# Ordering of the second-layernorm transposes against their PSUM evacuation in a hand-synchronised gated attention and quantised-FFN kernel

A Trainium2 kernel in raw Bass, reviewed for correctness before it was run.

## The reference

~~~python
import numpy as np
import jax
import jax.numpy as jnp
def _softmax(x, axis=-1):
    return jax.nn.softmax(x, axis=axis)
def _gelu(x):
    return jax.nn.gelu(x, approximate=True)
def _silu(x):
    return jax.nn.silu(x)
def _sigmoid(x):
    return jax.nn.sigmoid(x)
def _layernorm(x, axis=-1, eps=1e-05):
    m = jnp.mean(x, axis=axis, keepdims=True)
    v = jnp.var(x, axis=axis, keepdims=True)
    return (x - m) / jnp.sqrt(v + eps)
def _scatter_add(tgt, idx, src, axis=0):
    return tgt.at[idx].add(src)
def _segment_sum(src, seg, n):
    return jax.ops.segment_sum(src, seg, n)
kernel_name = 'mk_flamingo_gated_d1_seqx_r4_978543'
def setup_inputs(seed: int=0):
    np.random.seed(seed)
    _w = jnp.asarray
    def _rec_inputs():
        import jax
        import jax.numpy as jnp
        _rk = jax.random.key(seed)
        x = 7.22e-05 + 1 * jax.random.normal(jax.random.fold_in(_rk, 1), (8, 256, 256), jnp.float32)
        _lenS = 256 - jax.random.randint(jax.random.fold_in(_rk, 7), (8,), 0, max(1, 256 // 4) + 1, jnp.int32)
        _lenS2 = 256 - jax.random.randint(jax.random.fold_in(_rk, 8), (8,), 0, max(1, 256 // 4) + 1, jnp.int32)
        _ctx_1024P = jax.random.normal(jax.random.fold_in(_rk, 11), (8, 16, 256), jnp.float32)
        _ctx_1024c = jax.random.dirichlet(jax.random.fold_in(_rk, 511), 0.3 * jnp.ones((16,), jnp.float32), (8, 256))
        _ctx_1024t = jnp.einsum('bsk,bkd->bsd', _ctx_1024c, _ctx_1024P)
        _ctx_1024t = _ctx_1024t * jax.lax.rsqrt(jnp.mean(jnp.square(_ctx_1024t)) + 1e-12) * 0.953939
        ctx_1024 = 4.13588e-05 + 0.999923 * (_ctx_1024t + 0.3 * jax.random.normal(jax.random.fold_in(_rk, 611), (8, 256, 256), jnp.float32))
        _g = jax.random.normal(jax.random.fold_in(_rk, 9001), (2, 1), jnp.float32)
        _g = jnp.sign(_g) * jnp.maximum(jnp.abs(_g), 1.0) + (_g == 0) * 1.0
        g_xattn = _g[0]
        g_ffn = _g[1]
        return (x, ctx_1024, g_xattn, g_ffn)
    x, ctx_1024, g_xattn, g_ffn = _rec_inputs()
    def _L0_xattn_setup():
        import jax, jax.numpy as jnp
        import numpy as np
        SEQD, EMBD, HEAD = (512, 256, 256)
        BATCH = 4
        key = jax.random.key(seed)
        ks = jax.random.split(key, 6)
        q = jax.random.normal(ks[0], (BATCH, SEQD, EMBD), dtype=jnp.float32)
        k = jax.random.normal(ks[1], (BATCH, SEQD, EMBD), dtype=jnp.float32)
        v = jax.random.normal(ks[2], (BATCH, SEQD, EMBD), dtype=jnp.float32)
        s = 1.0 / np.sqrt(EMBD)
        Wq = jax.random.uniform(ks[3], (HEAD, EMBD), jnp.float32, -s, s)
        Wk = jax.random.uniform(ks[4], (HEAD, EMBD), jnp.float32, -s, s)
        Wv = jax.random.uniform(ks[5], (HEAD, EMBD), jnp.float32, -s, s)
        return {'q': q, 'k': k, 'v': v, 'Wq': Wq, 'Wk': Wk, 'Wv': Wv}
    _L0_xattn_all = _L0_xattn_setup()
    _L0_xattn_in = {k: v for k, v in _L0_xattn_all.items() if k in ('Wq', 'Wk', 'Wv')}
    del _L0_xattn_all
    def _L0_ffn_setup():
        import jax, jax.numpy as jnp
        import numpy as np
        QMAX = 127.0
        def _ste_round(v):
            return v + jax.lax.stop_gradient(jnp.round(v) - v)
        def _act_fake_quant(x, clip_factor):
            scale = jax.nn.sigmoid(clip_factor) * jnp.max(jnp.abs(x)) / QMAX
            return jnp.clip(_ste_round(x / scale), -QMAX - 1.0, QMAX) * scale
        def _weight_fake_quant(w):
            scale = jnp.max(jnp.abs(w), axis=1, keepdims=True) / QMAX
            return jnp.clip(_ste_round(w / scale), -QMAX - 1.0, QMAX) * scale
        key = jax.random.key(seed)
        k1, k2, k3, k4 = jax.random.split(key, 4)
        B, S, H, I = (8, 2048, 256, 704)
        return {'x': jax.random.normal(k1, (B, S, H), dtype=jnp.float32), 'clip_x': jnp.full((1,), 4.0, dtype=jnp.float32), 'clip_down': jnp.full((1,), 4.0, dtype=jnp.float32), 'w_gate': jax.random.normal(k2, (I, H), dtype=jnp.float32) * 0.02, 'w_up': jax.random.normal(k3, (I, H), dtype=jnp.float32) * 0.02, 'w_down': jax.random.normal(k4, (H, I), dtype=jnp.float32) * 0.02}
    _L0_ffn_all = _L0_ffn_setup()
    _L0_ffn_in = {k: v for k, v in _L0_ffn_all.items() if k in ('clip_x', 'clip_down', 'w_gate', 'w_up', 'w_down')}
    del _L0_ffn_all
    return {'x': x, 'ctx_1024': ctx_1024, 'g_xattn': g_xattn, 'g_ffn': g_ffn, 'L0_xattn_Wq': _L0_xattn_in['Wq'], 'L0_xattn_Wk': _L0_xattn_in['Wk'], 'L0_xattn_Wv': _L0_xattn_in['Wv'], 'L0_ffn_clip_x': _L0_ffn_in['clip_x'], 'L0_ffn_clip_down': _L0_ffn_in['clip_down'], 'L0_ffn_w_gate': _L0_ffn_in['w_gate'], 'L0_ffn_w_up': _L0_ffn_in['w_up'], 'L0_ffn_w_down': _L0_ffn_in['w_down']}
def reference(x, ctx_1024, g_xattn, g_ffn, L0_xattn_Wq, L0_xattn_Wk, L0_xattn_Wv, L0_ffn_clip_x, L0_ffn_clip_down, L0_ffn_w_gate, L0_ffn_w_up, L0_ffn_w_down):
    import jax
    import jax.numpy as jnp
    def _L0_xattn_ref(q, k, v, Wq, Wk, Wv):
        import jax, jax.numpy as jnp
        import numpy as np
        SEQD, EMBD, HEAD = (512, 256, 256)
        BATCH = 4
        seqd = q.shape[1]
        qh = jnp.einsum('bse,he->bsh', q, Wq)
        kh = jnp.einsum('bse,he->bsh', k, Wk)
        vh = jnp.einsum('bse,he->bsh', v, Wv)
        scores = jnp.einsum('bqh,bkh->bqk', qh, kh) / jnp.sqrt(jnp.float32(HEAD))
        causal = jnp.tril(jnp.ones((seqd, seqd), dtype=bool))
        scores = jnp.where(causal, scores, -jnp.inf)
        probs = jax.nn.softmax(scores, axis=1)
        return jnp.einsum('bqk,bkh->bqh', probs, vh)
    def _L0_ffn_ref(x, clip_x, clip_down, w_gate, w_up, w_down):
        import jax, jax.numpy as jnp
        import numpy as np
        QMAX = 127.0
        def _ste_round(v):
            return v + jax.lax.stop_gradient(jnp.round(v) - v)
        def _act_fake_quant(x, clip_factor):
            scale = jax.nn.sigmoid(clip_factor) * jnp.max(jnp.abs(x)) / QMAX
            return jnp.clip(_ste_round(x / scale), -QMAX - 1.0, QMAX) * scale
        def _weight_fake_quant(w):
            scale = jnp.max(jnp.abs(w), axis=1, keepdims=True) / QMAX
            return jnp.clip(_ste_round(w / scale), -QMAX - 1.0, QMAX) * scale
        xq = _act_fake_quant(x, clip_x[0])
        gate = jnp.einsum('bsh,ih->bsi', xq, _weight_fake_quant(w_gate))
        up = jnp.einsum('bsh,ih->bsi', xq, _weight_fake_quant(w_up))
        h = _act_fake_quant(jax.nn.silu(gate) * up, clip_down[0])
        return jnp.einsum('bsi,hi->bsh', h, _weight_fake_quant(w_down))
    x = x + jnp.tanh(g_xattn[0]) * _L0_xattn_ref(_layernorm(x, axis=-1), ctx_1024, ctx_1024, L0_xattn_Wq, L0_xattn_Wk, L0_xattn_Wv)
    x = x + jnp.tanh(g_ffn[0]) * _L0_ffn_ref(_layernorm(x, axis=-1), L0_ffn_clip_x, L0_ffn_clip_down, L0_ffn_w_gate, L0_ffn_w_up, L0_ffn_w_down)
    return x
_drawn_inputs = setup_inputs
def setup_inputs(seed=0):
    import zlib
    import numpy as np
    out = dict(_drawn_inputs(seed))
    spreads = {}
    factors = {}
    for name, (base, spread) in spreads.items():
        noise = np.random.default_rng([zlib.crc32(name.encode()), seed]).standard_normal(out[name].shape)
        drawn = base * np.exp(spread * noise) if base else spread * noise
        out[name] = jnp.asarray(drawn.astype(out[name].dtype))
    for name, factor in factors.items():
        out[name] = (out[name] * factor).astype(out[name].dtype)
    return out
~~~

## The kernel before

This version failed with a data race:

~~~text
PsumBankConflict: PSUM bank conflict (core 0): PE WRITE(ps) and the earlier Activation READ(ps) both use PSUM bank 6, partitions 0-31, and nothing orders them: the earlier instruction is Activation instruction #90 and engine PE is only synchronized with Activation instructions through #86. Two engines may not access one 2048-byte PSUM bank within the same 32-partition quadrant at the same time, reads included and whether or not their bytes overlap (here partitions 0-127 on Activation and 0-127 on PE): the bank is one single-ported RAM per partition and the hardware does not arbitrate. On trn2 the NEFF runs to completion and NRT reports TRAINIUM_NC_ERROR_TYPE_PSUM_COLLISION (NRT_EXEC_COMPLETED_WITH_ERR, code 1004), a colliding read can return corrupted data and a colliding Activation or DVE write is mostly dropped; measured for every pairing of a PE write, an Activation read or write and a DVE read or write in one block, clean across quadrants and across banks. Order the two with a semaphore wait, or put them on different banks. (neuron-cc's scheduler fences such pairs, in a pass concourse does not run; Tile serializes the accesses to each PSUM bank.)
Prior Instruction I-829 : ACT TensorCopy wait:S[tr2_done]>=7 out=[dt.float32@xn2T_set+1536:[[4096, 128], [2048, 2], [1, 256]]] in=[dt.float32@ps_set+3072:[[4096, 128], [1, 512]]]  update:S[xn2T_ready]++1
[cut]
~~~

~~~python
from contextlib import ExitStack
import concourse.bass as bass
from concourse import mybir
P = 128
F32 = mybir.dt.float32
BF16 = mybir.dt.bfloat16
I16 = mybir.dt.int16
ALU = mybir.AluOpType
ACT = mybir.ActivationFunctionType
AX = mybir.AxisListType
QMAX = 127.0
LN_EPS = 1e-5
MASKED = -1e30
def at_least(engine, sem, value):
    if not isinstance(value, int) or value > 0:
        engine.wait_ge(sem, value)
def wait_alone(engine, sem, value, met):
    if not isinstance(value, int):
        engine.wait_ge(*met)
    engine.wait_ge(sem, value)
def gated_block(nc, x, ctx_in, g_xattn, g_ffn, Wq, Wk, Wv, clip_x, clip_down, w_gate, w_up, w_down, out):
    B, S, D = x.shape
    I = w_gate.shape[0]
    KT = D // P
    QT = S // P
    NT = B * QT
    HALF = B * S // 2
    CH = 512
    FULL = I // P
    REST = I - FULL * P
    SLOTS = FULL + 1
    assert S == 256 and D == 256 and REST == P // 2 and B % 2 == 0 and HALF == 2 * CH
    SCORE_SCALE = float(D) ** -0.5
    x_tiles = x.rearrange("b (t p) d -> p (b t) d", p=P)
    ctx_tiles = ctx_in.rearrange("b (t p) d -> p (b t) d", p=P)
    out_tiles = out.rearrange("b (t p) d -> p (b t) d", p=P).rearrange("p (s c) d -> p s c d", s=2)
    with ExitStack() as stack:
        def sb(name, shape, dt=F32):
            return stack.enter_context(nc.sbuf_tensor(name, shape, dt))
        def sem(name):
            return stack.enter_context(nc.semaphore(name))
        xs = sb("xs", [P, NT, D])
        ctx_nat = [sb(f"ctx_nat{p}", [P, QT, D]) for p in range(2)]
        wq_sb = sb("wq_sb", [P, KT, D])
        wk_sb = sb("wk_sb", [P, KT, D])
        wv_sb = sb("wv_sb", [P, KT, D])
        wgu = sb("wgu", [P, SLOTS, 2, D])
        wd = sb("wd", [P, KT, SLOTS * P])
        scalars = sb("scalars", [P, 4])
        tanh_g = sb("tanh_g", [P, 2])
        exp_clip = sb("exp_clip", [P, 2])
        one_exp = sb("one_exp", [P, 2])
        sig_clip = sb("sig_clip", [P, 2])
        clip_scale = sb("clip_scale", [P, 2])
        ident = sb("ident", [P, P])
        ident_bf = sb("ident_bf", [P, P], BF16)
        causal = sb("causal", [P, P], BF16)
        ones = sb("ones", [P, P])
        minus_half = sb("minus_half", [P, QT])
        a_sb = sb("a_sb", [P, KT, D])
        wvT = sb("wvT", [P, KT, D])
        bn1 = sb("bn1", [P, QT, 6])
        bn2 = sb("bn2", [P, QT, 6])
        mv1 = [sb(f"mv1_{p}", [P, QT, 2]) for p in range(2)]
        mv2 = [sb(f"mv2_{p}", [P, QT, 2]) for p in range(2)]
        var1 = [sb(f"var1_{p}", [P, QT]) for p in range(2)]
        var2 = [sb(f"var2_{p}", [P, QT]) for p in range(2)]
        rstd1 = [sb(f"rstd1_{p}", [P, QT]) for p in range(2)]
        rstd2 = [sb(f"rstd2_{p}", [P, QT]) for p in range(2)]
        xn = [sb(f"xn{p}", [P, QT, D]) for p in range(2)]
        xnT = [sb(f"xnT{p}", [P, KT, S]) for p in range(2)]
        ctxT = [sb(f"ctxT{p}", [P, KT, S]) for p in range(2)]
        uT = [sb(f"uT{p}", [P, KT, S]) for p in range(2)]
        neg_max = [sb(f"neg_max{p}", [P, QT]) for p in range(2)]
        row_sum = [sb(f"row_sum{p}", [P, QT]) for p in range(2)]
        inv_sum = [sb(f"inv_sum{p}", [P, QT]) for p in range(2)]
        probs0 = [sb(f"probs0_{p}", [P, S]) for p in range(2)]
        probs1 = [sb(f"probs1_{p}", [P, P]) for p in range(2)]
        vh = [sb(f"vh{p}", [P, QT, D]) for p in range(2)]
        xn2 = [sb(f"xn2_{p}", [P, QT, D]) for p in range(2)]
        xn2T = sb("xn2T", [P, KT, B * S])
        xmax = sb("xmax", [P, B])
        wmax = sb("wmax", [P, SLOTS, 2])
        wscale = sb("wscale", [P, SLOTS, 2])
        winv = sb("winv", [P, SLOTS, 2])
        wgu_i16 = sb("wgu_i16", [P, 2, 2, D], I16)
        wgu_q = sb("wgu_q", [P, SLOTS, 2, D], BF16)
        wdmax = sb("wdmax", [P, KT])
        wdscale = sb("wdscale", [P, KT])
        wdinv = sb("wdinv", [P, KT])
        wd_i16 = sb("wd_i16", [P, KT, SLOTS * P], I16)
        wd_q = sb("wd_q", [P, KT, SLOTS * P], BF16)
        wguT = sb("wguT", [P, SLOTS, 2, KT, P], BF16)
        wdT = sb("wdT", [P, SLOTS, D], BF16)
        wd_diag = sb("wd_diag", [P, KT, P])
        wd_row = sb("wd_row", [P, D])
        col_max = sb("col_max", [P, 2])
        one_max = sb("one_max", [1, 2])
        act_scale = sb("act_scale", [P, 2])
        act_inv = sb("act_inv", [P, 2])
        gu_scale = sb("gu_scale", [P, SLOTS, 2])
        xq_i16 = sb("xq_i16", [P, KT, B * S], I16)
        xq = sb("xq", [P, KT, B * S], BF16)
        silu = [sb(f"silu{p}", [P, HALF]) for p in range(2)]
        unit_scale = [sb(f"unit_scale{p}", [P, 1]) for p in range(2)]
        hid = sb("hid", [P, 2 * FULL + 1, HALF])
        hmax = sb("hmax", [P, 2 * FULL + 1])
        out_scale = sb("out_scale", [P, D])
        hq_i16 = [sb(f"hq_i16_{p}", [P, 2 * FULL + 1, P], I16) for p in range(2)]
        hq = [sb(f"hq{p}", [P, 2 * FULL + 1, P], BF16) for p in range(2)]
        ffn = [sb(f"ffn{p}", [P, 2, D]) for p in range(2)]
        res = [sb(f"res{p}", [P, 2, D]) for p in range(2)]
        ps = stack.enter_context(nc.psum_tensor("ps", [P, 8, CH], F32))
        XT, CT, U, SC, VH, OUT, X2T, MISC = range(8)
        def bank(n):
            return ps[:, n, :]
        def bank2(n):
            return ps[:, n, :].rearrange("p (t d) -> p t d", t=2)
        qkv_in = sem("qkv_in")
        scalars_in = sem("scalars_in")
        x_in = [sem(f"x_in{p}") for p in range(2)]
        c_in = [sem(f"c_in{p}") for p in range(2)]
        wgu_in = sem("wgu_in")
        wd_in = sem("wd_in")
        zeroed = sem("zeroed")
        consts = sem("consts")
        tanh_done = sem("tanh_done")
        exp_clip_done = sem("exp_clip_done")
        clip_step = sem("clip_step")
        wv_tr = sem("wv_tr")
        a_mm = sem("a_mm")
        wvT_ready = sem("wvT_ready")
        a_ready = sem("a_ready")
        bn1_done = sem("bn1_done")
        mv1_done = sem("mv1_done")
        var1_done = sem("var1_done")
        rstd1_done = sem("rstd1_done")
        xn_ready = sem("xn_ready")
        tr_done = sem("tr_done")
        xnT_ready = sem("xnT_ready")
        ctxT_ready = sem("ctxT_ready")
        u_done = sem("u_done")
        uT_ready = sem("uT_ready")
        scores_done = sem("scores_done")
        max_done = sem("max_done")
        exp_done = sem("exp_done")
        inv_sum_done = sem("inv_sum_done")
        vh_done = sem("vh_done")
        vh_ready = sem("vh_ready")
        attn_done = sem("attn_done")
        x1_done = sem("x1_done")
        bn2_done = sem("bn2_done")
        mv2_done = sem("mv2_done")
        var2_done = sem("var2_done")
        rstd2_done = sem("rstd2_done")
        xn2_ready = sem("xn2_ready")
        tr2_done = sem("tr2_done")
        xn2T_ready = sem("xn2T_ready")
        xmax_done = sem("xmax_done")
        wmax_done = sem("wmax_done")
        wscale_done = sem("wscale_done")
        winv_done = sem("winv_done")
        wint_done = sem("wint_done")
        wgu_q_done = [sem(f"wgu_q_done{p}") for p in range(2)]
        wdmax_done = sem("wdmax_done")
        wdscale_done = sem("wdscale_done")
        wdinv_done = sem("wdinv_done")
        wdint_done = sem("wdint_done")
        wd_q_done = sem("wd_q_done")
        wgu_tr = sem("wgu_tr")
        wguT_ready = sem("wguT_ready")
        wd_tr = sem("wd_tr")
        wdT_ready = sem("wdT_ready")
        wd_diag_done = sem("wd_diag_done")
        wd_row_mm = sem("wd_row_mm")
        wd_row_ready = sem("wd_row_ready")
        col_max_done = sem("col_max_done")
        max_turned = sem("max_turned")
        one_max_done = sem("one_max_done")
        max_spread = sem("max_spread")
        act_scale_done = sem("act_scale_done")
        act_inv_done = sem("act_inv_done")
        gu_scale_done = sem("gu_scale_done")
        xq_int_done = [sem(f"xq_int_done{p}") for p in range(2)]
        xq_ready = sem("xq_ready")
        gate_done = sem("gate_done")
        up_done = sem("up_done")
        silu_done = sem("silu_done")
        unit_scale_done = sem("unit_scale_done")
        hid_done = sem("hid_done")
        hmax_done = sem("hmax_done")
        out_scale_done = sem("out_scale_done")
        hq_int_act = sem("hq_int_act")
        hq_int_dve = sem("hq_int_dve")
        hq_ready = sem("hq_ready")
        down_done = sem("down_done")
        ffn_done = sem("ffn_done")
        res_done = sem("res_done")
        stored = [sem(f"stored{p}") for p in range(2)]
        block = stack.enter_context(nc.Block())
        @block.sync
        def _(sp):
            def load_x(b, j, p):
                at_least(sp, x_in[p], 16 * j)
                sp.dma_start(xs[:, bass.ds(QT * b, QT), :], x_tiles[:, bass.ds(QT * b, QT), :]).then_inc(x_in[p], 16)
            def load_ctx(b, j, p):
                at_least(sp, tr_done, b - 1)
                sp.dma_start(ctx_nat[p][:], ctx_tiles[:, bass.ds(QT * b, QT), :]).then_inc(c_in[p], 16)
            load_x(0, 0, 0)
            sp.dma_start(wk_sb[:], Wk.rearrange("(t p) d -> p t d", p=P)).then_inc(qkv_in, 16)
            load_ctx(0, 0, 0)
            load_x(1, 0, 1)
            load_ctx(1, 0, 1)
            for n, w in enumerate((w_gate, w_up)):
                sp.dma_start(wgu[:, 0:FULL, n, :],
                             w[0:FULL * P, :].rearrange("(t p) d -> p t d", p=P)).then_inc(wgu_in, 16)
                for q in range(2):
                    sp.dma_start(wgu[q * REST:(q + 1) * REST, FULL, n, :], w[FULL * P:I, :]).then_inc(wgu_in, 16)
            with sp.Fori(1, B // 2) as j:
                for p in range(2):
                    load_x(2 * j + p, j, p)
                    load_ctx(2 * j + p, j, p)
            wd_rows = w_down.rearrange("(t p) i -> p t i", p=P)
            sp.dma_start(wd[:, :, 0:I], wd_rows).then_inc(wd_in, 16)
            sp.dma_start(wd[:, :, I:SLOTS * P], wd_rows[:, :, FULL * P:I]).then_inc(wd_in, 16)
            def store(c, k, p):
                sp.wait_ge(res_done, c + 1)
                sp.dma_start(out_tiles[:, :, bass.ds(c, 1), :].rearrange("p s c d -> p s (c d)"),
                             res[p][:]).then_inc(stored[p], 16)
            with sp.Fori(0, 4) as k:
                for p in range(2):
                    store(2 * k + p, k, p)
            for p in range(2):
                sp.wait_ge(stored[p], 16 * 4)
        @block.gpsimd
        def _(pool):
            nc.gpsimd.memset(ident[:], 0.0).then_inc(zeroed, 1)
            nc.gpsimd.memset(causal[:], 0.0).then_inc(zeroed, 1)
            nc.gpsimd.memset(minus_half[:], -0.5).then_inc(consts, 1)
            nc.gpsimd.memset(ones[:], 1.0).then_inc(consts, 1)
            pool.wait_ge(zeroed, 2)
            nc.gpsimd.affine_select(out=ident[:], in_=ident[:], compare_op=ALU.not_equal, fill=1.0, base=0,
                                    pattern=[[-1, P]], channel_multiplier=1).then_inc(consts, 1)
            nc.gpsimd.affine_select(out=causal[:], in_=causal[:], compare_op=ALU.is_ge, fill=MASKED, base=0,
                                    pattern=[[1, P]], channel_multiplier=-1).then_inc(consts, 1)
            pool.wait_ge(consts, 4)
            nc.gpsimd.tensor_copy(ident_bf[:], ident[:]).then_inc(consts, 1)
            def rstd(b, p, var_done, var, dst, done):
                pool.wait_ge(var_done, b + 1)
                nc.gpsimd.tensor_tensor(dst[p][:], var[p][:], minus_half[:], ALU.pow).then_inc(done, 1)
            def weight_ints(s, p):
                pool.wait_ge(wint_done, s + 1)
                nc.gpsimd.tensor_copy(wgu_q[:, bass.ds(s, 1), :, :].rearrange("p s n d -> p (s n d)"),
                                      wgu_i16[:, p, :, :].rearrange("p n d -> p (n d)")).then_inc(wgu_q_done[p], 1)
            rstd(0, 0, var1_done, var1, rstd1, rstd1_done)
            rstd(1, 1, var1_done, var1, rstd1, rstd1_done)
            with pool.Fori(0, B // 2 - 1) as j:
                for p in range(2):
                    b = 2 * j + p
                    rstd(b + 2, p, var1_done, var1, rstd1, rstd1_done)
                    rstd(b, p, var2_done, var2, rstd2, rstd2_done)
                    weight_ints(b, p)
            rstd(B - 2, 0, var2_done, var2, rstd2, rstd2_done)
            pool.wait_ge(wdint_done, KT)
            nc.gpsimd.tensor_copy(wd_q[:], wd_i16[:]).then_inc(wd_q_done, 1)
            rstd(B - 1, 1, var2_done, var2, rstd2, rstd2_done)
            def add_residual(c, k, p):
                pool.wait_ge(ffn_done, c + 1)
                at_least(pool, stored[p], 16 * k)
                x1 = xs[:].rearrange("p (s c) d -> p s c d", s=2)[:, :, bass.ds(c, 1), :]
                nc.gpsimd.tensor_tensor(res[p][:], ffn[p][:], x1.rearrange("p s c d -> p s (c d)"),
                                        ALU.add).then_inc(res_done, 1)
            for p in range(2):
                add_residual(p, 0, p)
            with pool.Fori(1, 4) as k:
                for p in range(2):
                    add_residual(2 * k + p, k, p)
        @block.tensor
        def _(pe):
            def transposes(b, j, p):
                pe.wait_ge(xn_ready, b + 1)
                at_least(pe, xnT_ready, b)
                for e in range(KT):
                    for t in range(QT):
                        nc.tensor.transpose(bank2(XT)[:, e, t * P:(t + 1) * P], xn[p][:, t, e * P:(e + 1) * P],
                                            ident[:])
                pe.wait_ge(c_in[p], 16 * (j + 1))
                at_least(pe, ctxT_ready, b)
                for e in range(KT):
                    for t in range(QT):
                        last = nc.tensor.transpose(bank2(CT)[:, e, t * P:(t + 1) * P],
                                                   ctx_nat[p][:, t, e * P:(e + 1) * P], ident[:])
                last.then_inc(tr_done, 1)
            def project_queries(b, p):
                pe.wait_ge(xnT_ready, b + 1)
                at_least(pe, uT_ready, b)
                for f in range(KT):
                    for e in range(KT):
                        last = nc.tensor.matmul(bank2(U)[:, f, :], a_sb[:, e, f * P:(f + 1) * P], xnT[p][:, e, :],
                                                start=(e == 0), stop=(e == KT - 1))
                last.then_inc(u_done, 1)
            def scores(b, p):
                pe.wait_ge(uT_ready, b + 1)
                pe.wait_ge(ctxT_ready, b + 1)
                at_least(pe, exp_done, b)
                for k, (c0, n) in enumerate(((0, S), (S, P))):
                    for f in range(KT):
                        nc.tensor.matmul(bank(SC)[:, c0:c0 + n], ctxT[p][:, f, k * P:(k + 1) * P],
                                         uT[p][:, f, k * P:S], start=(f == 0), stop=False)
                    last = nc.tensor.matmul(bank(SC)[:, c0:c0 + P], ident_bf[:], causal[:], start=False, stop=True)
                last.then_inc(scores_done, 1)
            def values(b, p):
                pe.wait_ge(ctxT_ready, b + 1)
                at_least(pe, vh_ready, b)
                for k in range(QT):
                    for e in range(KT):
                        last = nc.tensor.matmul(bank2(VH)[:, k, :], ctxT[p][:, e, k * P:(k + 1) * P], wvT[:, e, :],
                                                start=(e == 0), stop=(e == KT - 1))
                last.then_inc(vh_done, 1)
            def attend(b, p):
                pe.wait_ge(exp_done, b + 1)
                pe.wait_ge(vh_ready, b + 1)
                nc.tensor.matmul(bank2(OUT)[:, 0, :], probs0[p][:, 0:P], vh[p][:, 0, :], start=True, stop=True)
                nc.tensor.matmul(bank2(OUT)[:, 1, :], probs0[p][:, P:S], vh[p][:, 0, :], start=True, stop=False)
                nc.tensor.matmul(bank2(OUT)[:, 1, :], probs1[p][:], vh[p][:, 1, :], start=False,
                                 stop=True).then_inc(attn_done, 1)
            def transposes2(b, p):
                pe.wait_ge(xn2_ready, b + 1)
                for e in range(KT):
                    for t in range(QT):
                        last = nc.tensor.transpose(bank2(X2T)[:, e, t * P:(t + 1) * P],
                                                   xn2[p][:, t, e * P:(e + 1) * P], ident[:])
                last.then_inc(tr2_done, 1)
            pe.wait_ge(consts, 5)
            pe.wait_ge(qkv_in, 16 * 3)
            for h in range(KT):
                for e in range(KT):
                    last = nc.tensor.transpose(bank2(MISC)[:, e, h * P:(h + 1) * P], wv_sb[:, h, e * P:(e + 1) * P],
                                               ident[:])
            last.then_inc(wv_tr, 1)
            for e in range(KT):
                for h in range(KT):
                    last = nc.tensor.matmul(bank2(U)[:, e, :], wq_sb[:, h, e * P:(e + 1) * P], wk_sb[:, h, :],
                                            start=(h == 0), stop=(h == KT - 1))
            last.then_inc(a_mm, 1)
            transposes(0, 0, 0)
            pe.wait_ge(a_ready, 1)
            project_queries(0, 0)
            scores(0, 0)
            transposes(1, 0, 1)
            pe.wait_ge(wvT_ready, 1)
            values(0, 0)
            project_queries(1, 1)
            with pe.Fori(0, B // 2 - 1) as j:
                for p in range(2):
                    b = 2 * j + p
                    attend(b, p)
                    scores(b + 1, 1 - p)
                    transposes(b + 2, j + 1, p)
                    values(b + 1, 1 - p)
                    project_queries(b + 2, p)
                    transposes2(b, p)
            attend(B - 2, 0)
            scores(B - 1, 1)
            values(B - 1, 1)
            for p in range(2):
                pe.wait_ge(wgu_q_done[p], SLOTS // 2)
            pe.wait_ge(uT_ready, B)
            for n, bk in enumerate((XT, CT, U)):
                view = ps[:, bk, :].bitcast(BF16).rearrange("p (s n k i) -> p s n k i", s=2, n=2, k=KT)
                for s in range(2):
                    for g in range(2):
                        for k in range(KT):
                            last = nc.tensor.transpose(view[:, s, g, k, :],
                                                       wgu_q[:, 2 * n + s, g, k * P:(k + 1) * P], ident_bf[:])
                last.then_inc(wgu_tr, 1)
            transposes2(B - 2, 0)
            attend(B - 1, 1)
            pe.wait_ge(wd_q_done, 1)
            for n, bk in enumerate((SC, MISC)):
                view = ps[:, bk, :].bitcast(BF16)[:, 0:3 * D].rearrange("p (s h) -> p s h", s=3)
                for s in range(3):
                    i0 = (3 * n + s) * P
                    for t in range(KT):
                        last = nc.tensor.transpose(view[:, s, t * P:(t + 1) * P], wd_q[:, t, i0:i0 + P], ident_bf[:])
                last.then_inc(wd_tr, 1)
            pe.wait_ge(wd_diag_done, 1)
            nc.tensor.matmul(bank(VH)[:, 0:D], ones[:], wd_diag[:].rearrange("p t i -> p (t i)"), start=True,
                             stop=True).then_inc(wd_row_mm, 1)
            transposes2(B - 1, 1)
            def spread_max(n, bk):
                pe.wait_ge(col_max_done, n + 1)
                nc.tensor.transpose(ps[0:1, bk, 0:P], col_max[:, n:n + 1], ident[:]).then_inc(max_turned, 1)
                pe.wait_ge(one_max_done, n + 1)
                nc.tensor.matmul(ps[:, bk, P:P + 1], ones[0:1, :], one_max[0:1, n:n + 1], start=True,
                                 stop=True).then_inc(max_spread, 1)
            spread_max(0, OUT)
            pe.wait_ge(wguT_ready, 3)
            pe.wait_ge(wd_row_ready, 1)
            pe.wait_ge(act_scale_done, 1)
            pe.wait_ge(wdT_ready, 2)
            pe.wait_ge(xn2T_ready, B)
            def hidden(i, n, half):
                for g, (free, done) in enumerate(((silu_done, gate_done), (hid_done, up_done))):
                    at_least(pe, free, n - 1)
                    for c in range(2):
                        if isinstance(n, int) and g == 0:
                            pe.wait_ge(xq_ready, 2 * half + c + 1)
                        for k in range(KT):
                            col = (2 * half + c) * CH
                            last = nc.tensor.matmul(
                                bank(4 * half + 2 * g + c),
                                wguT[:, bass.ds(i, 1), g, k, :].rearrange("p s i -> p (s i)"),
                                xq[:, k, col:col + CH], start=(k == 0), stop=(k == KT - 1))
                    last.then_inc(done, 1)
            for half in range(2):
                hidden(0, half, half)
            with pe.Fori(1, FULL) as i:
                for half in range(2):
                    hidden(i, 2 * i + half, half)
            for g, (free, done) in enumerate(((silu_done, gate_done), (hid_done, up_done))):
                pe.wait_ge(free, 2 * FULL - 1)
                for c in range(2):
                    for half in range(2):
                        rows = slice(half * REST, (half + 1) * REST)
                        for k in range(KT):
                            col = (2 * half + c) * CH
                            last = nc.tensor.matmul(ps[rows, 2 * g + c, :], wguT[:, FULL, g, k, rows],
                                                    xq[:, k, col:col + CH], start=(k == 0), stop=(k == KT - 1))
                last.then_inc(done, 1)
            pe.wait_ge(hid_done, 2 * FULL)
            spread_max(1, 7)
            def down(c, p):
                pe.wait_ge(hq_ready, c + 1)
                at_least(pe, ffn_done, c - 1)
                for half in range(2):
                    dst = bank(2 * p + half)[:, 0:D]
                    for i in range(FULL):
                        nc.tensor.matmul(dst, hq[p][:, 2 * i + half, :], wdT[:, i, :], start=(i == 0), stop=False)
                    rows = slice(half * REST, (half + 1) * REST)
                    last = nc.tensor.matmul(dst, hq[p][rows, 2 * FULL, :], wdT[rows, FULL, :], start=False, stop=True)
                last.then_inc(down_done, 1)
            for p in range(2):
                down(p, p)
            with pe.Fori(1, 4) as k:
                for p in range(2):
                    down(2 * k + p, p)
        @block.scalar
        def _(act):
            act.dma_start(wq_sb[:], Wq.rearrange("(t p) d -> p t d", p=P)).then_inc(qkv_in, 16)
            act.dma_start(wv_sb[:], Wv.rearrange("(t p) d -> p t d", p=P)).then_inc(qkv_in, 16)
            for n, s in enumerate((g_xattn, g_ffn, clip_x, clip_down)):
                act.dma_start(scalars[:, n:n + 1], s.rearrange("(a b) -> a b", a=1).to_broadcast([P, 1])).then_inc(
                    scalars_in, 16)
            def xnT_out(b, p):
                act.wait_ge(tr_done, b + 1)
                nc.scalar.copy(xnT[p][:], bank2(XT)).then_inc(xnT_ready, 1)
            def ctxT_out(b, p):
                act.wait_ge(tr_done, b + 1)
                nc.scalar.copy(ctxT[p][:], bank2(CT)).then_inc(ctxT_ready, 1)
            def uT_out(b, p):
                act.wait_ge(u_done, b + 1)
                nc.scalar.copy(uT[p][:], bank2(U)).then_inc(uT_ready, 1)
            def exponentials(b, p):
                act.wait_ge(max_done, b + 1)
                nc.scalar.activation(probs0[p][:], bank(SC)[:, 0:S], ACT.Exp, bias=neg_max[p][:, 0:1],
                                     accum_out=row_sum[p][:, 0:1])
                nc.scalar.activation(probs1[p][:], bank(SC)[:, S:S + P], ACT.Exp, bias=neg_max[p][:, 1:2],
                                     accum_out=row_sum[p][:, 1:2]).then_inc(exp_done, 1)
            def values_out(b, p):
                act.wait_ge(vh_done, b + 1)
                act.wait_ge(inv_sum_done, b + 1)
                for k in range(QT):
                    last = nc.scalar.activation(vh[p][:, k, :], bank2(VH)[:, k, :], ACT.Copy,
                                                scale=inv_sum[p][:, k:k + 1])
                last.then_inc(vh_ready, 1)
            def xn2T_out(b, p):
                wait_alone(act, tr2_done, b + 1, (scalars_in, 16))
                nc.scalar.copy(xn2T[:, :, bass.ds(b * S, S)], bank2(X2T)).then_inc(xn2T_ready, 1)
            def weight_ints(s, p):
                act.wait_ge(winv_done, s + 1)
                for g in range(2):
                    last = nc.scalar.activation(wgu_i16[:, p, g, :],
                                                wgu[:, bass.ds(s, 1), g, :].rearrange("p s d -> p (s d)"), ACT.Copy,
                                                scale=winv[:, bass.ds(s, 1), g])
                last.then_inc(wint_done, 1)
            act.wait_ge(scalars_in, 16 * 4)
            nc.scalar.activation(tanh_g[:], scalars[:, 0:2], ACT.Tanh).then_inc(tanh_done, 1)
            nc.scalar.activation(exp_clip[:], scalars[:, 2:4], ACT.Exp, scale=-1.0).then_inc(exp_clip_done, 1)
            act.wait_ge(wv_tr, 1)
            act.wait_ge(tanh_done, 1)
            nc.scalar.activation(wvT[:], bank2(MISC), ACT.Copy, scale=tanh_g[:, 0:1]).then_inc(wvT_ready, 1)
            act.wait_ge(a_mm, 1)
            nc.scalar.activation(a_sb[:], bank2(U), ACT.Copy, scale=SCORE_SCALE).then_inc(a_ready, 1)
            xnT_out(0, 0)
            ctxT_out(0, 0)
            uT_out(0, 0)
            xnT_out(1, 1)
            exponentials(0, 0)
            ctxT_out(1, 1)
            values_out(0, 0)
            uT_out(1, 1)
            with act.Fori(0, B // 2 - 1) as j:
                for p in range(2):
                    b = 2 * j + p
                    xnT_out(b + 2, p)
                    exponentials(b + 1, 1 - p)
                    ctxT_out(b + 2, p)
                    values_out(b + 1, 1 - p)
                    uT_out(b + 2, p)
                    xn2T_out(b, p)
                    weight_ints(b, p)
            exponentials(B - 1, 1)
            values_out(B - 1, 1)
            act.wait_ge(wdinv_done, 1)
            for t in range(KT):
                nc.scalar.activation(wd_i16[:, t, :], wd[:, t, :], ACT.Copy, scale=wdinv[:, t:t + 1]).then_inc(
                    wdint_done, 1)
            for n, bk in enumerate((XT, CT, U)):
                act.wait_ge(wgu_tr, n + 1)
                nc.scalar.copy(wguT[:, 2 * n:2 * n + 2].rearrange("p s n k i -> p (s n k i)"),
                               ps[:, bk, :].bitcast(BF16)).then_inc(wguT_ready, 1)
            xn2T_out(B - 2, 0)
            for n, bk in enumerate((SC, MISC)):
                act.wait_ge(wd_tr, n + 1)
                nc.scalar.copy(wdT[:, 3 * n:3 * n + 3, :].rearrange("p s h -> p (s h)"),
                               ps[:, bk, :].bitcast(BF16)[:, 0:3 * D]).then_inc(wdT_ready, 1)
            act.wait_ge(wd_row_mm, 1)
            nc.scalar.copy(wd_row[:], bank(VH)[:, 0:D]).then_inc(wd_row_ready, 1)
            xn2T_out(B - 1, 1)
            act.wait_ge(act_inv_done, 1)
            for c in (1, 3):
                act.wait_ge(xn2T_ready, B)
                nc.scalar.activation(xq_i16[:, :, c * CH:(c + 1) * CH], xn2T[:, :, c * CH:(c + 1) * CH], ACT.Copy,
                                     scale=act_inv[:, 0:1]).then_inc(xq_int_done[1], 1)
            def silu_unit(i, n, half):
                nc.scalar.copy(unit_scale[half][:], gu_scale[:, bass.ds(i, 1), 0]).then_inc(unit_scale_done, 1)
                at_least(act, hid_done, n - 1)
                act.wait_ge(gate_done, n + 1)
                act.wait_ge(unit_scale_done, n + 1)
                nc.scalar.activation(silu[half][:], ps[:, 4 * half:4 * half + 2, :].rearrange("p c n -> p (c n)"),
                                     ACT.Silu, scale=unit_scale[half][:]).then_inc(silu_done, 1)
            act.wait_ge(gu_scale_done, 1)
            for half in range(2):
                silu_unit(0, half, half)
            with act.Fori(1, FULL) as i:
                for half in range(2):
                    silu_unit(i, 2 * i + half, half)
            silu_unit(FULL, 2 * FULL, 0)
            act.wait_ge(act_inv_done, 2)
            def hidden_ints(c, p):
                at_least(act, hq_ready, c - 1)
                act.wait_ge(act_inv_done, 2)
                nc.scalar.activation(hq_i16[p][:, 0:ACT_SLOTS, :], hid[:, 0:ACT_SLOTS, bass.ds(c * P, P)], ACT.Copy,
                                     scale=act_inv[:, 1:2]).then_inc(hq_int_act, 1)
            for p in range(2):
                hidden_ints(p, p)
            with act.Fori(1, 4) as k:
                for p in range(2):
                    hidden_ints(2 * k + p, p)
        @block.vector
        def _(dve):
            def stats1(b, j, p):
                wait_alone(dve, x_in[p], 16 * (j + 1), (x_in[p], 16))
                for t in range(QT):
                    last = nc.vector.bn_stats(bn1[:, t, :],
                                              xs[:, bass.ds(QT * b + t, 1), :].rearrange("p t d -> p (t d)"))
                last.then_inc(bn1_done, 1)
            def variance1(b, p):
                for t in range(QT):
                    last = nc.vector.bn_aggr(mv1[p][:, t, :], bn1[:, t, :])
                last.then_inc(mv1_done, 1)
                dve.wait_ge(mv1_done, b + 1)
                nc.vector.tensor_scalar(var1[p][:], mv1[p][:, :, 1], LN_EPS, None, ALU.add).then_inc(var1_done, 1)
            def apply1(b, p):
                dve.wait_ge(rstd1_done, b + 1)
                at_least(dve, tr_done, b - 1)
                for t in range(QT):
                    last = nc.vector.tensor_scalar(xn[p][:, t, :],
                                                   xs[:, bass.ds(QT * b + t, 1), :].rearrange("p t d -> p (t d)"),
                                                   mv1[p][:, t, 0:1], rstd1[p][:, t:t + 1], ALU.subtract, ALU.mult)
                last.then_inc(xn_ready, 1)
            def row_max(b, p):
                dve.wait_ge(scores_done, b + 1)
                nc.vector.tensor_reduce(neg_max[p][:, 0:1], bank(SC)[:, 0:S], AX.X, ALU.max, negate=True)
                nc.vector.tensor_reduce(neg_max[p][:, 1:2], bank(SC)[:, S:S + P], AX.X, ALU.max,
                                        negate=True).then_inc(max_done, 1)
            def invert_sum(b, p):
                dve.wait_ge(exp_done, b + 1)
                nc.vector.reciprocal(inv_sum[p][:], row_sum[p][:]).then_inc(inv_sum_done, 1)
            def residual(b):
                dve.wait_ge(attn_done, b + 1)
                rows = xs[:, bass.ds(QT * b, QT), :]
                nc.vector.tensor_tensor(rows, bank2(OUT), rows, ALU.add).then_inc(x1_done, 1)
            def stats2(b, p):
                for t in range(QT):
                    last = nc.vector.bn_stats(bn2[:, t, :],
                                              xs[:, bass.ds(QT * b + t, 1), :].rearrange("p t d -> p (t d)"))
                last.then_inc(bn2_done, 1)
            def variance2(b, p):
                for t in range(QT):
                    last = nc.vector.bn_aggr(mv2[p][:, t, :], bn2[:, t, :])
                last.then_inc(mv2_done, 1)
                dve.wait_ge(mv2_done, b + 1)
                nc.vector.tensor_scalar(var2[p][:], mv2[p][:, :, 1], LN_EPS, None, ALU.add).then_inc(var2_done, 1)
            def apply2(b, p):
                dve.wait_ge(rstd2_done, b + 1)
                for t in range(QT):
                    last = nc.vector.tensor_scalar(xn2[p][:, t, :],
                                                   xs[:, bass.ds(QT * b + t, 1), :].rearrange("p t d -> p (t d)"),
                                                   mv2[p][:, t, 0:1], rstd2[p][:, t:t + 1], ALU.subtract, ALU.mult)
                last.then_inc(xn2_ready, 1)
            def largest2(b, p):
                dve.wait_ge(xn2_ready, b + 1)
                nc.vector.tensor_reduce(xmax[:, bass.ds(b, 1)], xn2[p][:].rearrange("p t d -> p (t d)"), AX.X,
                                        ALU.max, apply_absolute_value=True).then_inc(xmax_done, 1)
            def weight_scales(s):
                dve.wait_ge(wgu_in, 16 * 6)
                here = (slice(None), bass.ds(s, 1), slice(None))
                nc.vector.tensor_reduce(wmax[here].rearrange("p s n -> p (s n)"),
                                        wgu[:, bass.ds(s, 1), :, :].rearrange("p s n d -> p (s n) d"), AX.X, ALU.max,
                                        apply_absolute_value=True).then_inc(wmax_done, 1)
                dve.wait_ge(wmax_done, s + 1)
                nc.vector.tensor_scalar(wscale[here], wmax[here], 1.0 / QMAX, None, ALU.mult).then_inc(wscale_done, 1)
                dve.wait_ge(wscale_done, s + 1)
                nc.vector.reciprocal(winv[here], wscale[here]).then_inc(winv_done, 1)
            for p in range(2):
                stats1(p, 0, p)
                dve.wait_ge(bn1_done, p + 1)
                variance1(p, p)
                apply1(p, p)
            dve.wait_ge(exp_clip_done, 1)
            nc.vector.tensor_scalar(one_exp[:], exp_clip[:], 1.0, None, ALU.add).then_inc(clip_step, 1)
            dve.wait_ge(clip_step, 1)
            nc.vector.reciprocal(sig_clip[:], one_exp[:]).then_inc(clip_step, 1)
            dve.wait_ge(clip_step, 2)
            nc.vector.tensor_scalar(clip_scale[:], sig_clip[:], 1.0 / QMAX, None, ALU.mult).then_inc(clip_step, 1)
            row_max(0, 0)
            invert_sum(0, 0)
            with dve.Fori(0, B // 2 - 1) as j:
                for p in range(2):
                    b = 2 * j + p
                    stats1(b + 2, j + 1, p)
                    dve.wait_ge(bn1_done, b + 3)
                    residual(b)
                    variance1(b + 2, p)
                    apply1(b + 2, p)
                    dve.wait_ge(x1_done, b + 1)
                    row_max(b + 1, 1 - p)
                    stats2(b, p)
                    dve.wait_ge(bn2_done, b + 1)
                    invert_sum(b + 1, 1 - p)
                    variance2(b, p)
                    apply2(b, p)
                    largest2(b, p)
                    weight_scales(b)
            residual(B - 2)
            dve.wait_ge(x1_done, B - 1)
            row_max(B - 1, 1)
            stats2(B - 2, 0)
            dve.wait_ge(bn2_done, B - 1)
            invert_sum(B - 1, 1)
            variance2(B - 2, 0)
            dve.wait_ge(wd_in, 16 * 2)
            nc.vector.tensor_reduce(wdmax[:], wd[:], AX.X, ALU.max, apply_absolute_value=True).then_inc(wdmax_done, 1)
            dve.wait_ge(wdmax_done, 1)
            nc.vector.tensor_scalar(wdscale[:], wdmax[:], 1.0 / QMAX, None, ALU.mult).then_inc(wdscale_done, 1)
            dve.wait_ge(wdscale_done, 1)
            nc.vector.reciprocal(wdinv[:], wdscale[:]).then_inc(wdinv_done, 1)
            apply2(B - 2, 0)
            largest2(B - 2, 0)
            for t in range(KT):
                last = nc.vector.tensor_scalar(wd_diag[:, t, :], ident[:], wdscale[:, t:t + 1], None, ALU.mult)
            last.then_inc(wd_diag_done, 1)
            residual(B - 1)
            dve.wait_ge(x1_done, B)
            stats2(B - 1, 1)
            dve.wait_ge(bn2_done, B)
            variance2(B - 1, 1)
            apply2(B - 1, 1)
            largest2(B - 1, 1)
            def global_scale(n, bk, parts, parts_done, count):
                dve.wait_ge(parts_done, count)
                nc.vector.tensor_reduce(col_max[:, n:n + 1], parts, AX.X, ALU.max).then_inc(col_max_done, 1)
                dve.wait_ge(max_turned, n + 1)
                nc.vector.tensor_reduce(one_max[0:1, n:n + 1], ps[0:1, bk, 0:P], AX.X, ALU.max).then_inc(
                    one_max_done, 1)
                dve.wait_ge(max_spread, n + 1)
                dve.wait_ge(clip_step, 3)
                nc.vector.tensor_scalar(act_scale[:, n:n + 1], ps[:, bk, P:P + 1], clip_scale[:, n:n + 1], None,
                                        ALU.mult).then_inc(act_scale_done, 1)
                dve.wait_ge(act_scale_done, n + 1)
                nc.vector.reciprocal(act_inv[:, n:n + 1], act_scale[:, n:n + 1]).then_inc(act_inv_done, 1)
            global_scale(0, OUT, xmax[:], xmax_done, B)
            dve.wait_ge(act_inv_done, 1)
            dve.wait_ge(xn2T_ready, B)
            for c in (0, 1, 2, 3):
                cols = (slice(None), slice(None), slice(c * CH, (c + 1) * CH))
                if c % 2 == 0:
                    nc.vector.tensor_scalar(xq_i16[cols], xn2T[cols], act_inv[:, 0:1], None, ALU.mult).then_inc(
                        xq_int_done[0], 1)
                dve.wait_ge(xq_int_done[c % 2], c // 2 + 1)
                nc.vector.tensor_scalar(xq[cols], xq_i16[cols], QMAX, -QMAX - 1, ALU.min, ALU.max).then_inc(
                    xq_ready, 1)
                if c == 0:
                    nc.vector.tensor_scalar(gu_scale[:], wscale[:], act_scale[:, 0:1], None, ALU.mult).then_inc(
                        gu_scale_done, 1)
            def product(i, n, half):
                dve.wait_ge(up_done, n + 1)
                dve.wait_ge(silu_done, n + 1)
                nc.vector.scalar_tensor_tensor(
                    out=hid[:, bass.ds(n, 1), :].rearrange("p s n -> p (s n)"),
                    in0=ps[:, 4 * half + 2:4 * half + 4, :].rearrange("p c n -> p (c n)"),
                    scalar=gu_scale[:, bass.ds(i, 1), 1], in1=silu[half][:], op0=ALU.mult,
                    op1=ALU.mult).then_inc(hid_done, 1)
            def largest_hidden(n):
                dve.wait_ge(hid_done, n + 1)
                nc.vector.tensor_reduce(hmax[:, bass.ds(n, 1)],
                                        hid[:, bass.ds(n, 1), :].rearrange("p s n -> p (s n)"), AX.X, ALU.max,
                                        apply_absolute_value=True).then_inc(hmax_done, 1)
            dve.wait_ge(gu_scale_done, 1)
            product(0, 0, 0)
            product(0, 1, 1)
            largest_hidden(0)
            with dve.Fori(1, FULL) as i:
                for half in range(2):
                    product(i, 2 * i + half, half)
                    largest_hidden(2 * i + half - 1)
            product(FULL, 2 * FULL, 0)
            largest_hidden(2 * FULL - 1)
            largest_hidden(2 * FULL)
            global_scale(1, 7, hmax[:], hmax_done, 2 * FULL + 1)
            dve.wait_ge(wd_row_ready, 1)
            dve.wait_ge(tanh_done, 1)
            nc.vector.tensor_scalar(out_scale[:], wd_row[:], act_scale[:, 1:2], tanh_g[:, 1:2], ALU.mult,
                                    ALU.mult).then_inc(out_scale_done, 1)
            dve.wait_ge(act_inv_done, 2)
            def hidden_ints(c, p):
                at_least(dve, down_done, c - 1)
                nc.vector.tensor_scalar(hq_i16[p][:, ACT_SLOTS:, :], hid[:, ACT_SLOTS:, bass.ds(c * P, P)],
                                        act_inv[:, 1:2], None, ALU.mult).then_inc(hq_int_dve, 1)
                dve.wait_ge(hq_int_dve, c + 1)
                dve.wait_ge(hq_int_act, c + 1)
                nc.vector.tensor_scalar(hq[p][:], hq_i16[p][:], QMAX, -QMAX - 1, ALU.min, ALU.max).then_inc(
                    hq_ready, 1)
            def scale_out(c, p):
                dve.wait_ge(down_done, c + 1)
                at_least(dve, res_done, c - 1)
                for half in range(2):
                    last = nc.vector.tensor_tensor(ffn[p][:, half, :], bank(2 * p + half)[:, 0:D], out_scale[:], ALU.mult)
                last.then_inc(ffn_done, 1)
            dve.wait_ge(out_scale_done, 1)
            hidden_ints(0, 0)
            hidden_ints(1, 1)
            scale_out(0, 0)
            with dve.Fori(1, 4) as k:
                hidden_ints(2 * k, 0)
                scale_out(2 * k - 1, 1)
                hidden_ints(2 * k + 1, 1)
                scale_out(2 * k, 0)
            scale_out(7, 1)
ACT_SLOTS = 7
_INS = ["x", "ctx_1024", "g_xattn", "g_ffn", "L0_xattn_Wq", "L0_xattn_Wk", "L0_xattn_Wv", "L0_ffn_clip_x",
        "L0_ffn_clip_down", "L0_ffn_w_gate", "L0_ffn_w_up", "L0_ffn_w_down"]
def kernel(**inputs):
    import numpy as np
    import concourse.bacc as bacc
    from concourse.bass_utils import run_bass_kernel_spmd
    nc = bacc.Bacc("TRN2", target_bir_lowering=False, num_devices=1)
    arrays, args = {}, []
    for name in _INS:
        a = np.ascontiguousarray(inputs[name])
        arrays[f"in_{name}"] = a
        args.append(nc.dram_tensor(f"in_{name}", a.shape, mybir.dt.from_np(a.dtype), kind="ExternalInput").ap())
    shape = np.shape(inputs["x"])
    out = nc.dram_tensor("out_0", shape, F32, kind="ExternalOutput").ap()
    gated_block(nc, *args, out)
    r = run_bass_kernel_spmd(nc, [arrays], core_ids=[0])
    return r.results[0]["out_0"]
~~~

## The change

The kernel runs a gated cross-attention layer and a gated, fake-quantised SwiGLU FFN on five engines, with every semaphore written by hand. Each batch's normalised rows are transposed by the PE into the single `X2T` bank, and ACT copies that bank into `xn2T`. The change makes the PE wait, before the last two batches' transposes, until ACT has copied out the preceding batch. The bank is then never rewritten while it is still being read.

~~~diff
--- before.py
+++ after.py
@@ -373,8 +373,9 @@
                         for k in range(KT):
                             last = nc.tensor.transpose(view[:, s, g, k, :],
                                                        wgu_q[:, 2 * n + s, g, k * P:(k + 1) * P], ident_bf[:])
                 last.then_inc(wgu_tr, 1)
+            pe.wait_ge(xn2T_ready, B - 2)
             transposes2(B - 2, 0)
             attend(B - 1, 1)
             pe.wait_ge(wd_q_done, 1)
             for n, bk in enumerate((SC, MISC)):
@@ -386,8 +387,9 @@
                 last.then_inc(wd_tr, 1)
             pe.wait_ge(wd_diag_done, 1)
             nc.tensor.matmul(bank(VH)[:, 0:D], ones[:], wd_diag[:].rearrange("p t i -> p (t i)"), start=True,
                              stop=True).then_inc(wd_row_mm, 1)
+            pe.wait_ge(xn2T_ready, B - 1)
             transposes2(B - 1, 1)
             def spread_max(n, bk):
                 pe.wait_ge(col_max_done, n + 1)
                 nc.tensor.transpose(ps[0:1, bk, 0:P], col_max[:, n:n + 1], ident[:]).then_inc(max_turned, 1)
~~~

## The check

The check is the build for the chip, then a run in the instruction-level simulator with its race detector on. The run must end, and the outputs must be finite and agree with the reference within bounds. The ways it can end:

A. it passes
B. a data race: two accesses to the same memory (SBUF, PSUM or DRAM) that nothing orders, a PSUM bank conflict among them
C. a semaphore race: a wait that different increments can meet, or an increment or clear that is not ordered with a wait and can change what the wait sees
D. deadlock or hang: instructions wait on each other for ever, whether the build finds the cycle, the simulator stops, or the run times out
E. NaN or inf turns up in an output or on the way
F. wrong values: finite, but they differ from the reference by more than the check allows
G. a read of memory that was never written or still holds another tile's data, or an access out of bounds
H. the build refuses the kernel: no space, an operand or instruction that the hardware rules do not allow, or a check of the builder such as low-precision accumulation
I. the chip stops the program with an error

## The review, before the run

**The reported conflict.** The earlier ACT read waits `tr2_done>=7` and writes `xn2T` from column 1536, so it is `xn2T_out(6)`. It collided with `transposes2(7)` on bank 6. The new `pe.wait_ge(xn2T_ready, B - 1)` asks for 7, and the seventh increment comes from `xn2T_out(6)` itself. ACT is the only engine that increments this semaphore.

**The other transposes into X2T.**
- Loop: before `transposes2(b)`, `project_queries(b + 2)` waits `xnT_ready >= b+3`. ACT issues that copy after `xn2T_out(b-1)`, so the bank is free.
- Batch 6: `xn2T_ready >= 6` covers `xn2T_out(5)`. The chain `wgu_q_done` ← `wint_done` ← ACT `weight_ints(5)` already implied this.

**Deadlock from the new waits.**
- `xn2T_out(5)` needs only `tr2_done >= 6`, which the loop supplies.
- `xn2T_out(6)` follows `exponentials(7)`, `values_out(7)`, the `wd_i16` conversions and three `wguT` copies. These need `scores(7)`, `values(7)`, `wdinv_done` and `wgu_tr >= 3`.
- The PE work among those precedes the second wait, and the DVE work does not depend on `transposes2(7)`. There is no cycle.

**Tail, beyond where the earlier run stopped.** This deserves the least trust.
- Entry to `hidden`: banks 0–2 are covered by `wguT_ready 3`, banks 3 and 7 by `wdT_ready 2`, bank 4 by `wd_row_ready`, bank 5 by `act_scale_done 1` and bank 6 by `xn2T_ready 8`. All eight are closed.
- `spread_max(0, OUT)`: `col_max_done` follows `residual(7)` on DVE. `one_max_done` separates the DVE read from the second PE write.
- `hidden(n)`: gate banks wait `silu_done >= n-1` and up banks wait `hid_done >= n-1`. That is unit n-2, the last user of the same half.
- Remainder unit n=10 waits for 9, meaning n=8 is done in banks 0–3. Its two 64-row outputs fall in different quadrants, so each `start` clears only its own.
- `spread_max(1, 7)`: `hid_done >= 10` frees bank 7 after product 9.
- `silu[half]` is rewritten after `hid_done >= n-1`. `unit_scale` is written and read on ACT, with its own wait.
- `hmax_done` reaches 1 + 8 + 2 = 11 = `2 * FULL + 1`.
- `down(c)` waits `hq_ready c+1` and `ffn_done c-1`. Banks `2p`, `2p+1` were last read by `scale_out(c-2)`. The first two uses are ordered after silu 10 and product 10 through `hq_ready`.
- `hq[p]` waits `down_done c-1`, ACT's part of `hq_i16[p]` waits `hq_ready c-1`, `ffn[p]` waits `res_done c-1` and `res[p]` waits `stored[p] 16k`.
- Each `stored[p]` has one DMA in flight and ends at 64, which the final SP wait matches.
- DVE and PE interleave: `hidden_ints(3)` needs `down(1)`, while `down(3)` needs `scale_out(1)`, issued earlier on DVE. There is no cycle.

**Same-engine reads after writes.** `act_scale`, `act_inv`, `gu_scale`, `out_scale`, `xq_i16` and `hid` each have a wait on the producer. The Trainium skill's "VectorE: DVE Perf Modes" says program order alone is not enough there.

**Layout and coverage.** Slot 5 of `wgu` and columns 704–767 of `wd` are loaded as duplicates, so nothing unwritten is read. The ACT slots 0–6 and DVE slots 7–10 fill all of `hq_i16`. Token order `(b t)` matches `out_tiles` split as half × 8.

**Numerics.** Quantised integers of magnitude at most 128 are exact in bf16, and accumulation is fp32. Multiplying by a reciprocal instead of dividing can flip a few roundings by one step. Softmax runs over queries along the free dimension, as `axis=1` requires, and -1e30 keeps the mask finite.

**Build.** The earlier version built and ran deep into the kernel. The change adds only two immediate waits.

The remaining risk is something in the FFN tail's execution that the earlier run did not reach.

A 0.82, B 0.06, C 0.02, D 0.02, E 0.01, F 0.04, G 0.01, H 0.01, I 0.01

Forecast: A

## The result

The version passed the check.

## Why

**What the earlier run decides.** It failed on one pair: an ACT read that waits `tr2_done>=7` and writes `xn2T` from column 1536, against a later PE write to bank 6. Column 1536 is 6 × 256, so the read is `xn2T_out(B - 2)`. The only PE write to that bank after it in the attention phase is `transposes2(B - 1, 1)`.

PE was synchronised with ACT only through #86, and the read is #90. ACT's code order fits: two `wd_i16` activations, three `wguT` copies, then `xn2T_out(B - 2, 0)`. PE knew of the `wd_i16` pair through `pe.wait_ge(wd_q_done, 1)`, which Pool signals after `pool.wait_ge(wdint_done, KT)`. Counting ACT's six DMA starts and its compute instructions as executed, with waits left out, #86 is the second of that pair and #90 the copy.

**What the change orders.** `pe.wait_ge(xn2T_ready, B - 1)` asks for 7. Only `xn2T_out` on ACT increments this semaphore, once per batch, so the seventh increment is completion of the copy in the report. The version passed with this wait in place.

**Why the loop did not need it.** In the trip for batch b, `project_queries(b + 2, p)` precedes `transposes2(b, p)` and waits `xnT_ready` for b + 3. ACT issues `xnT_out(b + 2, p)` after the previous batch's `xn2T_out`. The peeled tail has no `project_queries`, so that cover is gone.

For batch 6 another chain remains. `pe.wait_ge(wgu_q_done[p], SLOTS // 2)` with p = 1 needs `weight_ints` for slot 5, and ACT issues that after `xn2T_out(5)`. The added wait for `B - 2` therefore states an order that already held. Batch 7 had no such chain.

**Small slips that would break it (not run).**
- Asking for `B` before the last transposes would hang. In code order the PE wait stands before `transposes2(B - 1, 1)`, whose last transpose gives the eighth `tr2_done`. `xn2T_out(B - 1, 1)` waits for that eighth count before giving the eighth `xn2T_ready`.
- Asking for `B - 2` in the second place would leave the reported race, since six increments say nothing about the copy of batch 6.
- Putting the `B - 1` wait ahead of `transposes2(B - 2, 0)` would hang, because that call supplies the seventh `tr2_done` for which the seventh copy waits.

**The tail after the old stop.** The pass covers it. `hidden` reuses all eight banks. The waits on `wguT_ready`, `wd_row_ready`, `act_scale_done`, `wdT_ready` and `xn2T_ready` free them. After that, `at_least(pe, free, n - 1)` names unit n − 2, the last user of the same half. `pe.wait_ge(hid_done, 2 * FULL)` asks for 10 before `spread_max(1, 7)`, which is product 9, the last reader of bank 7.

**Numbers.** Quantised integers stay within 128 in magnitude and are exact in bf16. The pass shows that multiplying by reciprocals stays within the bounds.

**What is not settled.** No run leaves out the `B - 2` wait alone, so its redundancy is read from code. It is consistent with the earlier report, whose earlier access is the copy of batch 6 and whose PE write is therefore batch 7's, but that report is cut. The size of the numerical margin is not shown.

## On a chip

The Trainium skill's "PSUM — Partial Sum Buffer" says the hardware does not arbitrate a bank between engines, so the chip depends on the same waits that the race detector accepted. No chip run is shown, so the chip's rounding in the float-to-int16 conversions remains open; it rests on nothing shown.

## The review in hindsight

The forecast was right. The deciding step was to identify the reported read from `tr2_done>=7` and the column offset 1536, and then to count that "the seventh increment comes from `xn2T_out(6)` itself". Checking that this copy needs nothing from the PE after the new wait closed the deadlock that an added wait most easily brings.

It also found the order that protects `transposes2` in the loop, and noted that the wait for batch 6 was already implied, so it did not credit both lines with the cure.

One gap is real but harmless. The review checks the banks at entry to `hidden`, yet does not say what frees `XT`, `CT`, `U`, `SC` and `MISC` for the weight transposes before that. The lines are there. `pe.wait_ge(uT_ready, B)` asks for the last copy of `U`, which ACT issues after the last copies of `XT` and `CT`. The `exp_done` wait in `attend(B - 1, 1)` frees `SC`, and `wvT_ready` frees `MISC`. These PE writes stand before the place where the earlier run stopped.

## What to carry to other kernels

When a loop is peeled, check each reused PSUM bank again in the epilogue: a wait that protected it in the loop may belong to a neighbouring call that the epilogue no longer makes. For an added wait, count which increment meets it, and confirm that the producer of that increment needs nothing that stands after the wait on the waiting engine. After a cure for a race, review the code past the old stopping point as well, since the failed run built it but did not execute it to the end.
